# A change to a kernel

A Trainium2 kernel in Tile for eight cores. Each change is traced through the code before it is run; then its result is given, and at the end why.

## The inputs

From the reference program:

~~~python
kernel_name = 'mk_adj_ffn_d1_adj_r2_6ab273'
~~~

The reference program's inputs, by name, type and shape, before any split over the cores:

~~~text
x: bfloat16 [1354, 256]
adj: bfloat16 [1354, 1354]
L0_gnn_Wq: bfloat16 [256, 256]
L0_gnn_bq: bfloat16 [256]
L0_gnn_Wk: bfloat16 [256, 256]
L0_gnn_bk: bfloat16 [256]
L0_gnn_Wv: bfloat16 [256, 256]
L0_gnn_bv: bfloat16 [256]
L0_ffn_router_w: bfloat16 [256, 8]
L0_ffn_w1: bfloat16 [8, 256, 1024]
L0_ffn_b1: bfloat16 [8, 1024]
L0_ffn_w2: bfloat16 [8, 1024, 256]
L0_ffn_b2: bfloat16 [8, 256]
L0_ffn_gamma: bfloat16 [8, 256]
L0_ffn_beta: bfloat16 [8, 256]
~~~

## The kernel

This version passes the check below.

~~~python
import concourse.bass as bass
from concourse import mybir
from concourse.replica_groups import get_cc_xor_peer_info
AF = mybir.ActivationFunctionType
OP = mybir.AluOpType
AX = mybir.AxisListType
BF = mybir.dt.bfloat16
F32 = mybir.dt.float32
U32 = mybir.dt.uint32
ET = mybir.EngineType
N, D, F, E = 1354, 256, 1024, 8
NT = 11
TC = 170
HB = 85
C = 64
def input_shard_spec():
    return {}
def kernel(tc, ins, outs):
    nc = tc.nc
    with tc.sbuf_pool(name="sb", bufs=1) as sb, tc.psum_pool(name="ps", bufs=1) as ps:
        with tc.manual_schedule(engines={ET.PE, ET.DVE, ET.Activation, ET.Pool, ET.SP}):
            res, every = body(tc, nc, ins, sb, ps)
        gather(tc, nc, res, every, outs[0])
def gather(tc, nc, res, every, out):
    for h in range(2):
        nc.sync.dma_start(out=out[h * HB:(h + 1) * HB, :], in_=res[h][:])
    dup = 8 * TC - N
    with tc.collective(replica_groups=[list(range(8))], shared_outs=[t[:] for t in every], sems=2) as cc:
        for arm in tc.SwitchCoreId([ET.Pool], n=256):
            rank = arm.logical % 8
            if rank:
                to = get_cc_xor_peer_info(arm.logical, rank, node_id_4=arm.node_id_4)
                for h in range(2):
                    cc.remote_dma(every[h][:, rank - 1, :], res[h][:], remote_sem=cc.sems[h],
                                  pid=to.peer_pid, routing_id=to.peer_routing_id, dma_engine_mask=to.peer_dma_mask)
            else:
                inc = sum(get_cc_xor_peer_info(arm.logical + r, r, node_id_4=arm.node_id_4).peer_dma_mask.bit_count()
                          for r in range(1, 8))
                cc.wait_entry_barrier(synchronizes=[])
                for h in range(2):
                    cc.wait_inc(cc.sems[h], inc, acquire=[every[h][:]])
    rows = out[TC:7 * TC, :].rearrange("(r h p) d -> h p r d", h=2, p=HB)
    nc.sync.dma_start(out=rows[0], in_=every[0][:, :6, :])
    nc.scalar.dma_start(out=out[7 * TC:N - HB, :], in_=every[0][dup:, 6, :])
    nc.sync.dma_start(out=rows[1], in_=every[1][:, :6, :])
    nc.scalar.dma_start(out=out[N - HB:, :], in_=every[1][:, 6, :])
def body(tc, nc, ins, sb, ps):
    V, S, G, T = nc.vector, nc.scalar, nc.gpsimd, nc.tensor
    def st(shape, dt=F32, name=None, bufs=1):
        return sb.tile(shape, dt, name=name, tag=name, bufs=bufs)
    nbuf = {"A": 2, "B": 4, "C": 1, "D": 1}
    def pt(tag, dt=F32):
        w = 512 if dt == F32 else 1024
        return ps.tile([128, w], dt, name="ps_" + tag + ("f" if dt == F32 else "h"), tag=tag, bufs=nbuf[tag])
    x_sb = st([128, NT, D], BF, "x_sb")
    adj = st([HB, 2, N], BF, "adj")
    xo = st([HB, 2, D], BF, "xo")
    wq = st([128, 2, D], BF, "wq")
    wk = st([128, 2, D], BF, "wk")
    wv = st([128, 2, D], BF, "wv")
    ones = st([128, 512], BF, "ones")
    V.memset(ones[:], 1.0)
    V.memset(x_sb[64:128, NT - 1, :], 0.0)
    idf = st([128, 128], F32, "idf")
    G.memset(idf[:], 0.0)
    G.affine_select(out=idf[:], in_=idf[:], compare_op=OP.not_equal, fill=1.0, base=0,
                    pattern=[[-1, 128]], channel_multiplier=1)
    def ldx(a, b):
        nc.sync.dma_start(out=x_sb[:, a:b, :], in_=ins["x"][a * 128:b * 128, :].rearrange("(t p) d -> p t d", p=128))
    pid = nc.scalar.partition_id()
    start = nc.s_assert_within(pid * TC - (pid // 7) * (8 * TC - N), 0, N - TC,
                               skip_runtime_bounds_check_because="pid is in range(8)")
    S.dma_start(out=xo[:], in_=ins["x"][bass.ds(start, TC), :].rearrange("(h p) d -> p h d", p=HB))
    S.dma_start(out=adj[:], in_=ins["adj"][bass.ds(start, TC), :].rearrange("(h p) j -> p h j", p=HB))
    S.preload_act_table_set("natural_log_exp_and_others")
    ldx(0, 2)
    nc.sync.dma_start(out=wk[:], in_=ins["L0_gnn_Wk"].rearrange("(t p) d -> p t d", p=128))
    ldx(2, 5)
    nc.sync.dma_start(out=wq[:], in_=ins["L0_gnn_Wq"].rearrange("(t p) d -> p t d", p=128))
    ldx(5, 8)
    ldx(8, 10)
    nc.sync.dma_start(out=x_sb[:N - 1280, 10, :], in_=ins["x"][1280:N, :])
    rw = st([128, 2, E], BF, "rw")
    nc.sync.dma_start(out=rw[:], in_=ins["L0_ffn_router_w"].rearrange("(t p) e -> p t e", p=128))
    rows = st([64, 128], BF, "rows")
    nc.sync.dma_start(out=rows[:], in_=ins["L0_ffn_b1"].rearrange("e (t p) -> (e t) p", p=128))
    nc.sync.dma_start(out=wv[:], in_=ins["L0_gnn_Wv"].rearrange("(t p) d -> p t d", p=128))
    w1, w2 = [], []
    for e in range(E):
        w1.append(st([128, 2, F], BF, f"w1_{e}"))
        w2.append(st([128, 8, D], BF, f"w2_{e}"))
        nc.sync.dma_start(out=w1[e][:], in_=ins["L0_ffn_w1"][e].rearrange("(t p) f -> p t f", p=128))
        nc.sync.dma_start(out=w2[e][:], in_=ins["L0_ffn_w2"][e].rearrange("(t p) d -> p t d", p=128))
    epa = st([128, 1], F32, "epa")
    V.memset(epa[:], 1e-5)
    epb = st([128, 1], F32, "epb")
    V.memset(epb[:], 1e-6)
    onf = st([128, 128], F32, "onf")
    G.memset(onf[:], 1.0)
    idb = st([128, 128], BF, "idb")
    V.tensor_copy(out=idb[:], in_=idf[:])
    id2 = st([HB, HB], BF, "id2")
    V.tensor_scalar(out=id2[:], in0=idf[:HB, :HB], scalar1=2.0, scalar2=None, op0=OP.mult)
    bqc = st([128, 2], BF, "bqc")
    G.dma_start(out=bqc[:], in_=ins["L0_gnn_bq"].rearrange("(t p) -> p t", p=128))
    bvc = st([128, 2], BF, "bvc")
    G.dma_start(out=bvc[:], in_=ins["L0_gnn_bv"].rearrange("(t p) -> p t", p=128))
    bv = st([1, D], BF, "bv")
    G.dma_start(out=bv[:], in_=ins["L0_gnn_bv"].rearrange("(o d) -> o d", o=1))
    wb = [pt("D")]
    def W(n, cols=512):
        for _ in range(n):
            T.matmul(out=wb[0][:, :cols], lhsT=ones[:, :128], rhs=ones[:, :cols], start=True, stop=True,
                     skip_group_check=True)
    def rstd(o, var, eps):
        S.activation(out=o, in_=var, func=AF.Ln, bias=eps)
        S.activation(out=o, in_=o, func=AF.Exp, scale=-0.5)
    class LN:
        def __init__(self, src, n, parts, name):
            self.src, self.n, self.parts = src, n, parts
            self.bs = st([parts, n, 6], F32, name + "_bs")
            self.mv = st([parts, n, 2], F32, name + "_mv")
            self.rs = st([parts, n], F32, name + "_rs")
            self.nm = st([parts, n], F32, name + "_nm")
        def stat(self, *idx):
            for i in idx:
                V.bn_stats(out=self.bs[:, i, :], in_=self.src[:, i, :])
        def aggr(self):
            for i in range(self.n):
                V.bn_aggr(out=self.mv[:, i, :], in_=self.bs[:, i, :])
        def stats(self):
            self.stat(*range(self.n))
            self.aggr()
        def rstd(self):
            rstd(self.rs[:], self.mv[:, :, 1], epa[:self.parts, :])
        def nmr(self):
            G.tensor_tensor(out=self.nm[:], in0=self.mv[:, :, 0], in1=self.rs[:], op=OP.mult)
            G.tensor_scalar(out=self.nm[:], in0=self.nm[:], scalar1=-1.0, scalar2=None, op0=OP.mult)
        def norm(self, eng, out, i):
            if eng == "A":
                S.activation(out=out, in_=self.src[:, i, :], func=AF.Identity, bias=self.nm[:, i:i + 1],
                             scale=self.rs[:, i:i + 1])
            else:
                (V if eng == "V" else G).tensor_scalar(out=out, in0=self.src[:, i, :], scalar1=self.mv[:, i, 0:1],
                                                       scalar2=self.rs[:, i:i + 1], op0=OP.subtract, op1=OP.mult)
    xnT = st([128, 2, N], BF, "xnT")
    lgs = [LN(x_sb[:, 0:4, :], 4, 128, "ln0"), LN(x_sb[:, 4:8, :], 4, 128, "ln1"), LN(x_sb[:, 8:11, :], 3, 128, "ln2")]
    lg0, lg1, lg2 = lgs
    lgo = LN(xo, 2, HB, "lno")
    xno = st([HB, 2, D], BF, "xno")
    xnoT = st([128, 2, TC], BF, "xnoT")
    dg = [st([128, 128], BF, f"dg{t}") for t in range(NT)]
    def rsj(t):
        return lgs[t // 4].rs[:, t % 4:t % 4 + 1]
    def diag(t, eng):
        if eng == "A":
            S.activation(out=dg[t][:], in_=idb[:], func=AF.Copy, scale=rsj(t))
        else:
            (V if eng == "V" else G).tensor_scalar(out=dg[t][:], in0=idb[:], scalar1=rsj(t), scalar2=None, op0=OP.mult)
    def rows_of(t):
        return min(128, N - t * 128)
    def tr(a, n):
        p = pt("A")
        for i in range(n):
            m = rows_of(a + i)
            for dt in range(2):
                T.matmul(out=p[:, dt * 256 + i * 128:dt * 256 + i * 128 + m],
                         lhsT=x_sb[:m, a + i, dt * 128:(dt + 1) * 128], rhs=dg[a + i][:m, :m], start=True, stop=True)
        return p
    def ev(p, a, n, eng):
        m = min((a + n) * 128, N) - a * 128
        o = xnT[:, :, a * 128:a * 128 + m]
        i = p[:].rearrange("p (t j) -> p t j", t=2)[:, :, :m]
        V.tensor_copy(out=o, in_=i) if eng == "V" else S.copy(out=o, in_=i)
    def nmean(w, name):
        sm = st([128, 2], F32, name + "_s")
        jk = st([128, 2, D], BF, name + "_j")
        nm = st([128, 2], BF, name)
        for t in range(2):
            S.activation(out=jk[:, t, :], in_=w[:, t, :], func=AF.Copy, accum_out=sm[:, t:t + 1])
        S.mul(out=nm[:], in_=sm[:], mul=-1.0 / D)
        return nm
    W(8)
    nmk = nmean(wk, "nmk")
    lg0.stat(0, 1, 2)
    lgo.stats()
    lg0.stat(3)
    lg0.aggr()
    lgo.rstd()
    lg0.rstd()
    gm = st([128, 2, D], BF, "gm")
    pg = pt("C")
    for dt in range(2):
        for ot in range(2):
            l = wq[:, ot, dt * 128:(dt + 1) * 128]
            T.matmul(out=pg[:, dt * D:(dt + 1) * D], lhsT=l, rhs=wk[:, ot, :], start=(ot == 0), stop=False)
            T.matmul(out=pg[:, dt * D:(dt + 1) * D], lhsT=l, rhs=nmk[:, ot:ot + 1].to_broadcast([128, D]),
                     start=False, stop=(ot == 1))
    W(2)
    for h in range(2):
        lgo.norm("V", xno[:, h, :], h)
    S.mul(out=gm[:], in_=pg[:].rearrange("p (t d) -> p t d", t=2), mul=1.0 / 16)
    lg1.stat(0)
    p = pt("B", BF)
    for h in range(2):
        for dt in range(2):
            T.transpose(out=p[:, dt * 256 + h * 86:dt * 256 + h * 86 + HB],
                        in_=xno[:, h, dt * 128:(dt + 1) * 128], identity=idb[:HB, :HB])
    diag(0, "V")
    diag(1, "V")
    diag(2, "A")
    diag(3, "A")
    p0 = tr(0, 2)
    for h in range(2):
        V.tensor_copy(out=xnoT[:, :, h * HB:(h + 1) * HB],
                      in_=p[:, :512].rearrange("p (t i) -> p t i", t=2)[:, :, h * 86:h * 86 + HB])
    ev(p0, 0, 2, "A")
    pc = pt("B")
    for dt in range(2):
        for ot in range(2):
            o = pc[:, 16 + dt:17 + dt]
            T.matmul(out=o, lhsT=wk[:, ot, dt * 128:(dt + 1) * 128], rhs=bqc[:, ot:ot + 1], start=(ot == 0), stop=False)
            T.matmul(out=o, lhsT=nmk[:, ot:ot + 1].to_broadcast([128, 128]), rhs=bqc[:, ot:ot + 1], start=False,
                     stop=(ot == 1))
    W(2)
    p1 = tr(2, 2)
    ev(p1, 2, 2, "A")
    tT = st([128, 2, TC], BF, "tT")
    ptt = [pt("C"), pt("B")]
    for dt2 in range(2):
        for dt in range(2):
            T.matmul(out=ptt[dt2][:, :TC], lhsT=gm[:, dt, dt2 * 128:(dt2 + 1) * 128],
                     rhs=xnoT[:, dt, :], start=(dt == 0), stop=(dt == 1))
    for dt in range(2):
        T.matmul(out=pc[:, 0:E], lhsT=ones[:, :128], rhs=rw[:, dt, :], start=(dt == 0), stop=(dt == 1))
    T.matmul(out=pc[:, 64:128], lhsT=rows[:], rhs=idb[:64, :64], start=True, stop=True)
    kb = st([128, 2], F32, "kb")
    V.tensor_scalar(out=kb[:], in0=pc[:, 16:18], scalar1=1.0 / 16, scalar2=None, op0=OP.mult)
    lg1.stat(1)
    for dt in range(2):
        V.tensor_scalar(out=tT[:, dt, :], in0=ptt[dt][:, :TC], scalar1=kb[:, dt:dt + 1], scalar2=None, op0=OP.add)
    lg1.stat(2, 3)
    lg1.aggr()
    lg1.rstd()
    diag(4, "A")
    diag(5, "A")
    diag(6, "G")
    diag(7, "G")
    lg2.stats()
    rwc = st([128, 2, E], F32, "rwc")
    rwp = st([128, 2, 2, E], BF, "rwp")
    for dt in range(2):
        V.scalar_tensor_tensor(out=rwc[:, dt, :], in0=pc[:, 0:E], scalar=-1.0 / D, in1=rw[:, dt, :],
                               op0=OP.mult, op1=OP.add)
    bcol = st([128, 64], F32, "bcol")
    groups = [(0, 512), (512, 1024), (1024, N)]
    sc = {}
    mxs = st([HB, 2, 3], F32, "mxs")
    nmx = st([HB, 2], F32, "nmx")
    def sadj(h, b, tag="B"):
        j0, j1 = groups[b]
        p = sc[h, b] = pt(tag)
        T.matmul(out=p[:HB, :j1 - j0], lhsT=id2[:], rhs=adj[:, h, j0:j1], start=True, stop=False)
    def scores(h, b):
        j0, j1 = groups[b]
        for dt in range(2):
            T.matmul(out=sc[h, b][:HB, :j1 - j0], lhsT=tT[:, dt, h * HB:(h + 1) * HB], rhs=xnT[:, dt, j0:j1],
                     start=False, stop=(dt == 1))
    def smax(h, b):
        j0, j1 = groups[b]
        V.tensor_reduce(out=mxs[:, h, b:b + 1], in_=sc[h, b][:HB, :j1 - j0], axis=AX.X, op=OP.max)
    def neg(h):
        V.tensor_reduce(out=nmx[:, h:h + 1], in_=mxs[:, h, :], axis=AX.X, op=OP.max, negate=True)
    sadj(0, 0)
    scores(0, 0)
    sadj(1, 0)
    scores(1, 0)
    p2 = tr(4, 2)
    p3 = tr(6, 2)
    sadj(0, 1)
    smax(0, 0)
    smax(1, 0)
    ev(p2, 4, 2, "A")
    ev(p3, 6, 2, "A")
    S.copy(out=bcol[:], in_=pc[:, 64:128])
    lg2.rstd()
    diag(8, "A")
    diag(9, "G")
    diag(10, "G")
    p4 = tr(8, 2)
    scores(0, 1)
    sadj(1, 1)
    scores(1, 1)
    ev(p4, 8, 2, "A")
    p5 = tr(10, 1)
    ev(p5, 10, 1, "A")
    smax(0, 1)
    smax(1, 1)
    sadj(0, 2, "D")
    sadj(1, 2, "C")
    scores(0, 2)
    scores(1, 2)
    smax(0, 2)
    neg(0)
    smax(1, 2)
    neg(1)
    nmv = nmean(wv, "nmv")
    G.tensor_copy(out=rwp[:, :, 0, :], in_=rwc[:])
    G.tensor_tensor(out=rwp[:, :, 1, :], in0=rwc[:], in1=rwp[:, :, 0, :], op=OP.subtract)
    b1r = st([128, E, 128], BF, "b1r")
    G.memset(b1r[:], 0.0)
    G.dma_start(out=b1r[0:4, :, :], in_=ins["L0_ffn_b1"][:, :F // 2].rearrange("e (t p) -> t e p", p=128))
    gam = st([E, D], BF, "gam")
    G.dma_start(out=gam[:], in_=ins["L0_ffn_gamma"][:, :])
    rows2 = st([16, 128], BF, "rows2")
    G.dma_start(out=rows2[:], in_=ins["L0_ffn_b2"].rearrange("e (t p) -> (e t) p", p=128))
    bet = st([E, D], BF, "bet")
    G.dma_start(out=bet[:], in_=ins["L0_ffn_beta"][:, :])
    eq = st([128, 4, 128], BF, "eq")
    G.affine_select(out=eq[:], in_=ones[:, :].rearrange("p (q r) -> p q r", q=4), compare_op=OP.is_ge, fill=0.0,
                    base=0, pattern=[[128, 4], [1, 128]], channel_multiplier=-C)
    G.affine_select(out=eq[:], in_=eq[:], compare_op=OP.is_ge, fill=0.0, base=C - 1,
                    pattern=[[-128, 4], [-1, 128]], channel_multiplier=C)
    tri = st([HB, HB], BF, "tri")
    G.affine_select(out=tri[:], in_=ones[:HB, :HB], compare_op=OP.is_ge, fill=0.0, base=0,
                    pattern=[[1, HB]], channel_multiplier=-1)
    ioe = st([HB, E], F32, "ioe")
    G.iota(ioe[:], pattern=[[1, E]], base=0, channel_multiplier=0, allow_small_or_imprecise_dtypes=True)
    iot = st([HB, C, E], BF, "iot")
    G.iota(iot[:], pattern=[[1, C], [0, E]], base=1, channel_multiplier=0, allow_small_or_imprecise_dtypes=True)
    every = [st([HB, 7, D], BF, f"every{h}") for h in range(2)]
    for t in every:
        G.memset(t[:], 0.0)
    pw = pt("A", BF)
    for dt in range(2):
        for h in range(2):
            T.transpose(out=pw[:, dt * 256 + h * 86:dt * 256 + h * 86 + HB],
                        in_=xo[:, h, dt * 128:(dt + 1) * 128], identity=idb[:HB, :HB])
    pvt = pt("A")
    for dt in range(2):
        for ot in range(2):
            o = pvt[:, dt * D + ot * 128:dt * D + (ot + 1) * 128]
            T.matmul(out=o, lhsT=wv[:, ot, dt * 128:(dt + 1) * 128], rhs=idb[:], start=True, stop=False)
            T.matmul(out=o, lhsT=nmv[:, ot:ot + 1].to_broadcast([128, 128]), rhs=idb[:], start=False, stop=True)
    xoT = st([128, 2, 172], BF, "xoT")
    S.copy(out=xoT[:], in_=pw[:, :512].rearrange("p (t i) -> p t i", t=2)[:, :, :172])
    wvT = st([128, 2, D], BF, "wvT")
    S.copy(out=wvT[:], in_=pvt[:].rearrange("p (t d) -> p t d", t=2))
    pv = pt("A")
    for dt in range(2):
        for ot in range(2):
            for k in range(2):
                o = pv[:, dt * E:(dt + 1) * E]
                T.matmul(out=o, lhsT=wv[:, ot, dt * 128:(dt + 1) * 128], rhs=rwp[:, ot, k, :],
                         start=(ot == 0 and k == 0), stop=False, skip_group_check=True)
                T.matmul(out=o, lhsT=nmv[:, ot:ot + 1].to_broadcast([128, 128]), rhs=rwp[:, ot, k, :],
                         start=False, stop=(ot == 1 and k == 1), skip_group_check=True)
    for h in range(2):
        for dt in range(2):
            for k in range(2):
                o = pv[:HB, 256 + h * E:256 + (h + 1) * E]
                T.matmul(out=o, lhsT=bvc[:, dt:dt + 1].to_broadcast([128, HB]), rhs=rwp[:, dt, k, :],
                         start=(dt == 0 and k == 0), stop=False, skip_group_check=True)
                T.matmul(out=o, lhsT=xoT[:, dt, h * 86:h * 86 + HB], rhs=rwp[:, dt, k, :],
                         start=False, stop=(dt == 1 and k == 1), skip_group_check=True)
    pvs = st([128, 2, 2 * E], F32, "pvs")
    S.copy(out=pvs[:, 0, :], in_=pv[:, 0:2 * E])
    S.copy(out=pvs[:HB, 1, :], in_=pv[:HB, 256:256 + 2 * E])
    wvr = st([128, 2, 2, E], BF, "wvr")
    wvp = pvs[:, 0, :].rearrange("p (t e) -> p t e", t=2)
    G.tensor_copy(out=wvr[:, :, 0, :], in_=wvp)
    G.tensor_tensor(out=wvr[:, :, 1, :], in0=wvp, in1=wvr[:, :, 0, :], op=OP.subtract)
    P = st([HB, 2, N], BF, "P")
    PT = st([128, NT, TC], BF, "PT")
    rsum = st([HB, 2, 3], F32, "rsum")
    for h, b in ((0, 0), (0, 1), (1, 0), (1, 1), (0, 2), (1, 2)):
        j0, j1 = groups[b]
        S.activation(out=P[:, h, j0:j1], in_=sc[h, b][:HB, :j1 - j0], func=AF.Exp, bias=nmx[:, h:h + 1],
                     accum_out=rsum[:, h, b:b + 1])
    pu = []
    prev = None
    def uacc(ts):
        for t in ts:
            m = rows_of(t)
            for dt in range(2):
                T.matmul(out=pu[dt][:, :TC], lhsT=x_sb[:m, t, dt * 128:(dt + 1) * 128], rhs=PT[:m, t, :],
                         start=(t == 0), stop=(t == NT - 1))
    for ts in ((0, 1), (2, 3), (4, 5), (6, 7), (8, 9), (10,)):
        p = pt("A", BF)
        for h in range(2):
            for i, t in enumerate(ts):
                m = rows_of(t)
                T.transpose(out=p[:m, i * 256 + h * 86:i * 256 + h * 86 + HB], in_=P[:, h, t * 128:t * 128 + m],
                            identity=idb[:HB, :HB])
        for i, t in enumerate(ts):
            m = rows_of(t)
            V.tensor_scalar(out=PT[:m, t, :].rearrange("p (h i) -> p h i", h=2),
                            in0=p[:m, i * 256:i * 256 + 172].rearrange("p (h i) -> p h i", h=2)[:, :, :HB],
                            scalar1=rsj(t)[:m], scalar2=None, op0=OP.mult)
        if prev is None:
            pu += [pt("B"), pt("B")]
        else:
            uacc(prev)
        prev = ts
    acc = pt("D")
    for h in range(2):
        T.matmul(out=acc[:HB, h * D:(h + 1) * D], lhsT=ones[0:1, :HB], rhs=bv[:], start=(h == 0), stop=False,
                 skip_group_check=True)
        T.matmul(out=acc[:HB, h * D:(h + 1) * D], lhsT=idb[:HB, :HB], rhs=xo[:, h, :], start=False, stop=False,
                 skip_group_check=True)
    uacc(prev)
    wb[0] = pt("A")
    rsi = st([HB, 2], F32, "rsi")
    V.tensor_reduce(out=rsi[:], in_=rsum[:], axis=AX.X, op=OP.add)
    V.reciprocal(out=rsi[:], in_=rsi[:])
    uT = st([128, 2, TC], BF, "uT")
    V.tensor_copy(out=uT[:, 0, :], in_=pu[0][:, :TC])
    S.copy(out=uT[:, 1, :], in_=pu[1][:, :TC])
    pla, px = pt("B"), pt("B")
    for h in range(2):
        for dt in range(2):
            for k in range(2):
                T.matmul(out=pla[:HB, h * E:(h + 1) * E], lhsT=uT[:, dt, h * HB:(h + 1) * HB],
                         rhs=wvr[:, dt, k, :], start=(dt == 0 and k == 0), stop=(dt == 1 and k == 1),
                         skip_group_check=True)
    for h in range(2):
        for dt in range(2):
            T.matmul(out=px[:HB, h * D:(h + 1) * D], lhsT=uT[:, dt, h * HB:(h + 1) * HB], rhs=wvT[:, dt, :],
                     start=(dt == 0), stop=(dt == 1))
    at = st([HB, 2, D], BF, "at")
    pl = st([HB, 2 * E], F32, "pl")
    for h in range(2):
        V.scalar_tensor_tensor(out=pl[:, h * E:(h + 1) * E], in0=pla[:HB, h * E:(h + 1) * E], scalar=rsi[:, h:h + 1],
                               in1=pvs[:HB, 1, h * E:(h + 1) * E], op0=OP.mult, op1=OP.add)
        S.activation(out=at[:, h, :], in_=px[:HB, h * D:(h + 1) * D], func=AF.Copy, scale=rsi[:, h:h + 1])
        T.matmul(out=acc[:HB, h * D:(h + 1) * D], lhsT=idb[:HB, :HB], rhs=at[:, h, :],
                 start=False, stop=(h == 1), skip_group_check=True)
    x1 = acc[:HB, :].rearrange("p (h d) -> p h d", h=2)
    lx = LN(x1, 2, HB, "lx")
    v8 = st([HB, 2, 8], F32, "v8")
    i8 = st([HB, 2, 8], U32, "i8")
    for h in range(2):
        V.max(out=v8[:, h, :], in_=pl[:HB, h * E:(h + 1) * E])
    for h in range(2):
        V.max_index(out=i8[:, h, :], in_max=v8[:, h, :], in_values=pl[:HB, h * E:(h + 1) * E])
    mk = st([HB, 2, 2, E], BF, "mk")
    V.tensor_tensor(out=mk[:], in0=ioe[:].unsqueeze(1).unsqueeze(1).to_broadcast([HB, 2, 2, E]),
                    in1=i8[:, :, 0:2].rearrange("p h k -> p k h").unsqueeze(3).to_broadcast([HB, 2, 2, E]),
                    op=OP.is_equal)
    ms = st([HB, 2, E], BF, "ms")
    V.tensor_tensor(out=ms[:], in0=mk[:, 0], in1=mk[:, 1], op=OP.add)
    lx.stats()
    lx.rstd()
    W(1)
    pp = pt("A")
    T.matmul(out=pp[:HB, 0:E], lhsT=tri[:], rhs=ms[:, 0, :], start=True, stop=True)
    T.matmul(out=pp[:HB, E:2 * E], lhsT=tri[:], rhs=ms[:, 1, :], start=True, stop=False)
    T.matmul(out=pp[:HB, E:2 * E], lhsT=ones[:HB, :HB], rhs=ms[:, 0, :], start=False, stop=True)
    W(3)
    pm = st([HB, 2, E], BF, "pm")
    V.tensor_tensor(out=pm[:], in0=pp[:HB, :2 * E].rearrange("p (h e) -> p h e", h=2), in1=ms[:], op=OP.mult)
    sel = st([HB, 2, C, E], BF, "sel")
    def mksel(h):
        V.tensor_tensor(out=sel[:, h], in0=iot[:], in1=pm[:, h, :].unsqueeze(1).to_broadcast([HB, C, E]),
                        op=OP.is_equal)
    mksel(0)
    V.scalar_tensor_tensor(out=lx.nm[:], in0=lx.mv[:, :, 0], scalar=-1.0, in1=lx.rs[:], op0=OP.mult, op1=OP.mult)
    xf = st([HB, 2, D], BF, "xf")
    lx.norm("A", xf[:, 0, :], 0)
    mksel(1)
    lx.norm("A", xf[:, 1, :], 1)
    gamb = st([128, 4, D], BF, "gamb")
    for q2 in range(2):
        p = pt("B")
        for k in range(2):
            T.matmul(out=p[:, k * D:(k + 1) * D], lhsT=eq[:E, 2 * q2 + k, :], rhs=gam[:], start=True, stop=True)
        S.copy(out=gamb[:, 2 * q2:2 * q2 + 2, :], in_=p[:].rearrange("p (t d) -> p t d", t=2))
    W(4)
    p2c = pt("C")
    T.matmul(out=p2c[:, :16], lhsT=rows2[:], rhs=idb[:16, :16], start=True, stop=True)
    b2c = st([128, 16], F32, "b2c")
    S.copy(out=b2c[:], in_=p2c[:, :16])
    xs = st([128, 2, E, C], BF, "xs")
    for dt in range(2):
        p = pt("B")
        for h in range(2):
            T.matmul(out=p[:], lhsT=xf[:, h, dt * 128:(dt + 1) * 128], rhs=sel[:, h].rearrange("p c e -> p (c e)"),
                     start=(h == 0), stop=(h == 1))
        i = p[:].rearrange("p (c e) -> p e c", e=E)
        for e0 in (0, 4):
            if dt == 0:
                V.tensor_copy(out=xs[:, dt, e0:e0 + 4], in_=i[:, e0:e0 + 4])
            else:
                S.copy(out=xs[:, dt, e0:e0 + 4], in_=i[:, e0:e0 + 4])
    xsb = st([128, 2, E, C], BF, "xsb")
    for dt in range(2):
        G.tensor_tensor(out=xsb[:, dt], in0=xs[:, dt],
                        in1=b2c[:].rearrange("p (e t) -> p t e", t=2)[:, dt, :].unsqueeze(2).to_broadcast([128, E, C]),
                        op=OP.add)
    dl = st([HB, 2], F32, "dl")
    V.tensor_tensor(out=dl[:], in0=v8[:, :, 1], in1=v8[:, :, 0], op=OP.subtract)
    V.tensor_tensor(out=dl[:], in0=dl[:], in1=lx.rs[:], op=OP.mult)
    g2 = st([HB, 2, 2], F32, "g2")
    ex = st([HB, 2], F32, "ex")
    S.activation(out=ex[:], in_=dl[:], func=AF.Exp)
    V.tensor_scalar(out=dl[:], in0=ex[:], scalar1=1.0, scalar2=None, op0=OP.add)
    V.reciprocal(out=g2[:, 0, :], in_=dl[:])
    V.tensor_tensor(out=g2[:, 1, :], in0=ex[:], in1=g2[:, 0, :], op=OP.mult)
    wm = st([HB, 2, 2, E], F32, "wm")
    G.tensor_tensor(out=wm[:], in0=mk[:], in1=g2[:].unsqueeze(3).to_broadcast([HB, 2, 2, E]), op=OP.mult)
    wt = st([HB, 2, E], BF, "wt")
    G.tensor_tensor(out=wt[:], in0=wm[:, 0], in1=wm[:, 1], op=OP.add)
    ws = st([HB, 2, E, C], BF, "ws")
    for h in range(2):
        G.tensor_tensor(out=ws[:, h], in0=sel[:, h].rearrange("p c e -> p e c"),
                        in1=wt[:, h, :].unsqueeze(2).to_broadcast([HB, E, C]), op=OP.mult)
    hTs, pzs, zts = {}, {}, {}
    def Hst(e):
        hT = hTs[e] = st([128, 8, C], BF, "hT", bufs=3)
        pa, pb = pt("B"), pt("B")
        for ft in range(4, 8):
            for dt in range(2):
                T.matmul(out=pa[:, (ft - 4) * C:(ft - 3) * C], lhsT=w1[e][:, dt, ft * 128:(ft + 1) * 128],
                         rhs=xs[:, dt, e, :], start=(ft == 4 and dt == 0), stop=(ft == 7 and dt == 1))
        T.matmul(out=pb[:, :4 * C], lhsT=b1r[:, e, :], rhs=eq[:, 0:2, :].rearrange("p q r -> p (q r)"),
                 start=True, stop=False)
        for ft in range(4):
            for dt in range(2):
                T.matmul(out=pb[:, ft * C:(ft + 1) * C], lhsT=w1[e][:, dt, ft * 128:(ft + 1) * 128],
                         rhs=xs[:, dt, e, :], start=False, stop=(ft == 3 and dt == 1))
        for ft in range(4, 8):
            S.activation(out=hT[:, ft, :], in_=pa[:, (ft - 4) * C:(ft - 3) * C], func=AF.Relu,
                         bias=bcol[:, e * 8 + ft:e * 8 + ft + 1])
        V.tensor_scalar(out=hT[:, 0:4, :], in0=pb[:, :4 * C].rearrange("p (t c) -> p t c", c=C),
                        scalar1=0.0, scalar2=None, op0=OP.max)
    def Zst(e):
        q, e2 = divmod(e, 2)
        if e2 == 0:
            pzs[q] = pt("A")
        pz, hT = pzs[q], hTs[e]
        for ft in range(8):
            for dt in range(2):
                o = dt * 128 + e2 * C
                T.matmul(out=pz[:, o:o + C], lhsT=w2[e][:, ft, dt * 128:(dt + 1) * 128], rhs=hT[:, ft, :],
                         start=(e2 == 0 and ft == 0 and dt == 0), stop=(e2 == 1 and dt == 1 and ft == 7))
        if e2 == 1:
            zT = zts[q] = st([128, 2, 2, C], BF, "zT", bufs=2)
            V.tensor_tensor(out=zT[:], in0=pz[:, :256].rearrange("p (t e c) -> p t e c", t=2, e=2),
                            in1=xsb[:, :, e - 1:e + 1, :], op=OP.add)
    zgs = {}
    def Tst(q):
        z = pt("C" if q % 2 == 0 else "B")
        zT = zts[q]
        for dt in range(2):
            T.matmul(out=z[:, dt * 128:(dt + 1) * 128], lhsT=zT[:, dt].rearrange("p e c -> p (e c)"), rhs=idb[:],
                     start=True, stop=True)
        for h in range(2):
            T.matmul(out=z[:, 256 + h * HB:256 + (h + 1) * HB],
                     lhsT=ws[:, h, 2 * q:2 * q + 2, :].rearrange("p e c -> p (e c)"), rhs=idb[:HB, :HB],
                     start=True, stop=True)
        bs = st([128, 6], F32, "zbs", bufs=2)
        mv = st([128, 2], F32, "zmv", bufs=2)
        V.bn_stats(out=bs[:], in_=z[:, :D])
        V.bn_aggr(out=mv[:], in_=bs[:])
        zgs[q] = z, mv
    def Rst(q):
        z, mv = zgs[q]
        rs = st([128, 1], F32, "zrs", bufs=2)
        rstd(rs[:], mv[:, 1:2], epb[:])
        zg = st([128, D], BF, "zg", bufs=2)
        V.scalar_tensor_tensor(out=zg[:], in0=z[:, :D], scalar=mv[:, 0:1], in1=gamb[:, q, :],
                               op0=OP.subtract, op1=OP.mult)
        wsT = st([128, TC], BF, "wsT", bufs=2)
        S.activation(out=wsT[:], in_=z[:, 256:256 + TC], func=AF.Copy, scale=rs[:])
        zgs[q] = zg, wsT
    def ACC(q):
        zg, wsT = zgs[q]
        for h in range(2):
            T.matmul(out=acc[:HB, h * D:(h + 1) * D], lhsT=wsT[:, h * HB:(h + 1) * HB], rhs=zg[:],
                     start=False, stop=(q == 3), skip_group_check=True)
    W(1)
    Hst(0)
    Hst(1)
    Zst(0)
    p = pt("C")
    for h in range(2):
        T.matmul(out=p[:E, h * HB:(h + 1) * HB], lhsT=wt[:, h, :], rhs=idb[:HB, :HB], start=True, stop=True)
    wtT = st([E, TC], BF, "wtT")
    S.copy(out=wtT[:], in_=p[:E, :TC])
    Hst(2)
    Zst(1)
    for h in range(2):
        T.matmul(out=acc[:HB, h * D:(h + 1) * D], lhsT=wtT[:, h * HB:(h + 1) * HB], rhs=bet[:],
                 start=False, stop=False, skip_group_check=True)
    Hst(3)
    Zst(2)
    Tst(0)
    Hst(4)
    Rst(0)
    Zst(3)
    Hst(5)
    Zst(4)
    ACC(0)
    Tst(1)
    Hst(6)
    Rst(1)
    Zst(5)
    Hst(7)
    Zst(6)
    ACC(1)
    Tst(2)
    Zst(7)
    Rst(2)
    Tst(3)
    Rst(3)
    ACC(2)
    ACC(3)
    res = [st([HB, D], BF, f"res{h}") for h in range(2)]
    V.tensor_copy(out=res[0][:], in_=acc[:HB, :D])
    S.copy(out=res[1][:], in_=acc[:HB, D:])
    return res, every
~~~

## The check

Each version is built for the chip and then run in the instruction-level simulator with its race detector on. The run must end, and the outputs must be finite and agree with the reference within bounds. A version can fail by a data race, a semaphore race, a deadlock, NaN or inf, wrong values, a read of memory that it has not written, or a refusal by the build. The simulator fills memory that was never written with NaN and refuses most reads of bytes that still belong to an earlier tile. Tile gives a tile its slot at its first write; tiles of one tag take their slots in the order in which the code first writes them, while other ready work may be reordered; a deadlock over slots is found when the kernel is built.

## Change 1, to the kernel above

~~~diff
--- before.py
+++ after.py
@@ -215,44 +215,37 @@
         V.tensor_copy(out=xnoT[:, :, h * HB:(h + 1) * HB],
                       in_=p[:, :512].rearrange("p (t i) -> p t i", t=2)[:, :, h * 86:h * 86 + HB])
     ev(p0, 0, 2, "A")
-    pc = pt("B")
+    pk = pt("B")
     for dt in range(2):
         for ot in range(2):
-            o = pc[:, 16 + dt:17 + dt]
+            o = pk[:, dt:dt + 1]
             T.matmul(out=o, lhsT=wk[:, ot, dt * 128:(dt + 1) * 128], rhs=bqc[:, ot:ot + 1], start=(ot == 0), stop=False)
             T.matmul(out=o, lhsT=nmk[:, ot:ot + 1].to_broadcast([128, 128]), rhs=bqc[:, ot:ot + 1], start=False,
                      stop=(ot == 1))
-    W(2)
-    p1 = tr(2, 2)
-    ev(p1, 2, 2, "A")
+    kb = st([128, 2], F32, "kb")
+    V.tensor_scalar(out=kb[:], in0=pk[:, 0:2], scalar1=1.0 / 16, scalar2=None, op0=OP.mult)
     tT = st([128, 2, TC], BF, "tT")
     ptt = [pt("C"), pt("B")]
     for dt2 in range(2):
         for dt in range(2):
             T.matmul(out=ptt[dt2][:, :TC], lhsT=gm[:, dt, dt2 * 128:(dt2 + 1) * 128],
                      rhs=xnoT[:, dt, :], start=(dt == 0), stop=(dt == 1))
-    for dt in range(2):
-        T.matmul(out=pc[:, 0:E], lhsT=ones[:, :128], rhs=rw[:, dt, :], start=(dt == 0), stop=(dt == 1))
-    T.matmul(out=pc[:, 64:128], lhsT=rows[:], rhs=idb[:64, :64], start=True, stop=True)
-    kb = st([128, 2], F32, "kb")
-    V.tensor_scalar(out=kb[:], in0=pc[:, 16:18], scalar1=1.0 / 16, scalar2=None, op0=OP.mult)
+    p1 = tr(2, 2)
     lg1.stat(1)
-    for dt in range(2):
-        V.tensor_scalar(out=tT[:, dt, :], in0=ptt[dt][:, :TC], scalar1=kb[:, dt:dt + 1], scalar2=None, op0=OP.add)
+    S.activation(out=tT[:, 1, :], in_=ptt[1][:, :TC], func=AF.Identity, bias=kb[:, 1:2])
+    V.tensor_scalar(out=tT[:, 0, :], in0=ptt[0][:, :TC], scalar1=kb[:, 0:1], scalar2=None, op0=OP.add)
+    ev(p1, 2, 2, "A")
     lg1.stat(2, 3)
     lg1.aggr()
     lg1.rstd()
+    lg2.stats()
     diag(4, "A")
     diag(5, "A")
-    diag(6, "G")
-    diag(7, "G")
-    lg2.stats()
-    rwc = st([128, 2, E], F32, "rwc")
-    rwp = st([128, 2, 2, E], BF, "rwp")
-    for dt in range(2):
-        V.scalar_tensor_tensor(out=rwc[:, dt, :], in0=pc[:, 0:E], scalar=-1.0 / D, in1=rw[:, dt, :],
-                               op0=OP.mult, op1=OP.add)
-    bcol = st([128, 64], F32, "bcol")
+    diag(6, "V")
+    diag(7, "V")
+    lg2.rstd()
+    diag(8, "G")
+    diag(9, "G")
     groups = [(0, 512), (512, 1024), (1024, N)]
     sc = {}
     mxs = st([HB, 2, 3], F32, "mxs")
@@ -278,21 +271,17 @@
     p2 = tr(4, 2)
     p3 = tr(6, 2)
     sadj(0, 1)
-    smax(0, 0)
-    smax(1, 0)
     ev(p2, 4, 2, "A")
     ev(p3, 6, 2, "A")
-    S.copy(out=bcol[:], in_=pc[:, 64:128])
-    lg2.rstd()
-    diag(8, "A")
-    diag(9, "G")
-    diag(10, "G")
+    smax(0, 0)
+    diag(10, "V")
+    smax(1, 0)
+    scores(0, 1)
     p4 = tr(8, 2)
-    scores(0, 1)
+    p5 = tr(10, 1)
     sadj(1, 1)
     scores(1, 1)
     ev(p4, 8, 2, "A")
-    p5 = tr(10, 1)
     ev(p5, 10, 1, "A")
     smax(0, 1)
     smax(1, 1)
@@ -300,11 +289,22 @@
     sadj(1, 2, "C")
     scores(0, 2)
     scores(1, 2)
+    pc = pt("A")
+    for dt in range(2):
+        T.matmul(out=pc[:, 0:E], lhsT=ones[:, :128], rhs=rw[:, dt, :], start=(dt == 0), stop=(dt == 1))
+    T.matmul(out=pc[:, 8:72], lhsT=rows[:], rhs=idb[:64, :64], start=True, stop=True)
+    pcs = st([128, 72], F32, "pcs")
+    S.copy(out=pcs[:], in_=pc[:, :72])
+    bcol = pcs[:, 8:72]
+    rwc = st([128, 2, E], F32, "rwc")
+    rwp = st([128, 2, 2, E], BF, "rwp")
     smax(0, 2)
     neg(0)
     smax(1, 2)
     neg(1)
     nmv = nmean(wv, "nmv")
+    G.tensor_scalar(out=pcs[:, 0:E], in0=pcs[:, 0:E], scalar1=-1.0 / D, scalar2=None, op0=OP.mult)
+    G.tensor_tensor(out=rwc[:], in0=rw[:], in1=pcs[:, 0:E].unsqueeze(1).to_broadcast([128, 2, E]), op=OP.add)
     G.tensor_copy(out=rwp[:, :, 0, :], in_=rwc[:])
     G.tensor_tensor(out=rwp[:, :, 1, :], in0=rwc[:], in1=rwp[:, :, 0, :], op=OP.subtract)
     b1r = st([128, E, 128], BF, "b1r")
@@ -343,9 +343,9 @@
             T.matmul(out=o, lhsT=wv[:, ot, dt * 128:(dt + 1) * 128], rhs=idb[:], start=True, stop=False)
             T.matmul(out=o, lhsT=nmv[:, ot:ot + 1].to_broadcast([128, 128]), rhs=idb[:], start=False, stop=True)
     xoT = st([128, 2, 172], BF, "xoT")
-    S.copy(out=xoT[:], in_=pw[:, :512].rearrange("p (t i) -> p t i", t=2)[:, :, :172])
+    V.tensor_copy(out=xoT[:], in_=pw[:, :512].rearrange("p (t i) -> p t i", t=2)[:, :, :172])
     wvT = st([128, 2, D], BF, "wvT")
-    S.copy(out=wvT[:], in_=pvt[:].rearrange("p (t d) -> p t d", t=2))
+    V.tensor_copy(out=wvT[:], in_=pvt[:].rearrange("p (t d) -> p t d", t=2))
     pv = pt("A")
     for dt in range(2):
         for ot in range(2):
@@ -364,8 +364,8 @@
                 T.matmul(out=o, lhsT=xoT[:, dt, h * 86:h * 86 + HB], rhs=rwp[:, dt, k, :],
                          start=False, stop=(dt == 1 and k == 1), skip_group_check=True)
     pvs = st([128, 2, 2 * E], F32, "pvs")
-    S.copy(out=pvs[:, 0, :], in_=pv[:, 0:2 * E])
-    S.copy(out=pvs[:HB, 1, :], in_=pv[:HB, 256:256 + 2 * E])
+    V.tensor_copy(out=pvs[:, 0, :], in_=pv[:, 0:2 * E])
+    V.tensor_copy(out=pvs[:HB, 1, :], in_=pv[:HB, 256:256 + 2 * E])
     wvr = st([128, 2, 2, E], BF, "wvr")
     wvp = pvs[:, 0, :].rearrange("p (t e) -> p t e", t=2)
     G.tensor_copy(out=wvr[:, :, 0, :], in_=wvp)
~~~

### Trace

1. The diff, in order.
 - Hunk 1a: `pc` (tag B) becomes `pk`, columns 0:2 only; `kb` is read at once from `pk[:, 0:2]`; a `W(2)` goes.
 - Hunk 1b: `p1 = tr(2, 2)` moves behind the `ptt` matmuls; the router-sum and `rows` matmuls leave this place; `tT[:, 1]` moves to ScalarE, and `ev(p1...)` follows.
 - Hunk 1c: `lg2.stats()` and `lg2.rstd()` move up; diags 6 and 7 go to V, 8 and 9 to G; `rwc`, `rwp`, `bcol` leave.
 - Hunk 2: `smax(0, 0)`, `diag(10, "V")`, `smax(1, 0)`, `scores(0, 1)`, `p4`, `p5` are reordered.
 - Hunk 3: a new `pc = pt("A")`, SBUF `pcs` [128,72]; `bcol = pcs[:, 8:72]`; `rwc` is computed on GpSimd.
 - Hunks 4 and 5: `xoT`, `wvT`, `pvs` evacuations move from ScalarE to VectorE.

2. `pk`. For dt=0 the group on column 0 runs ot=0 start, three more matmuls, stop; then dt=1 starts on column 1. The Trainium skill's PSUM page says a starting matmul clears bits of the whole bank and leaves data. Column 0 is finished by then, so its sum stays. `kb` reads columns 0 and 1, both written. `bqc` arrives by the G DMA and `nmk` from ScalarE, both traced earlier. Legal and complete.

3. Is there a cycle around `ptt`? PE order is now `p` transposes, tr(0,2), pk, ptt[0], ptt[1], tr(2,2).
 - V order: both norms, `lg1.stat(0)`, diag 0, diag 1, two xnoT copies, kb, `lg1.stat(1)`, tT0.
 - S order: gm, diag 2, diag 3, ev p0, tT1, ev p1.
 ptt[0] needs tag C, held by `pg` until the `gm` copy on S, which comes before anything waiting for ptt. ptt needs xnoT, which needs only `p`, already behind on PE. kb waits for pk, earlier on PE. tr(2,2) needs dg2 and dg3, ahead of ev p0 on S; ev p0 needs tr(0,2), ahead of pk. Each wait points to something earlier in every queue.

4. The ScalarE tT: `S.activation(out=tT[:, 1, :], in_=ptt[1][:, :TC], func=AF.Identity, bias=kb[:, 1:2])`. Input is fp32 PSUM [128,170], output bf16 SBUF, bias [128,1] fp32 SBUF. The Trainium skill's ScalarE page gives func(scale*in+bias), so the value is ptt+kb as before. Identity is a function `norm("A")` already uses beside Ln and Exp. Meanwhile V reads ptt[0], a different tile in a different bank, so no bank is shared.

5. Tag B, four slots. First writes: p, pk, ptt[1], sc00, sc10, sc01, sc11, then the two pu.
 - p, pk, ptt[1], sc00 fill four.
 - sc10 needs p, freed by the xnoT copies.
 - sc01 needs pk, freed by kb.
 - sc11 needs ptt[1], freed by tT1 on S.
 All these readers precede smax and ev p2 on their queues. The pu pair waits for the exps as before. Before the change `pc` held its slot until the `bcol` copy; now pk is released earlier. No slot shortage.

6. Tags C and D. C: pg, ptt[0], sc(1,2); the last needs tT0 on V, which precedes smax(0,0). D: the warm-up tile is last written by the remaining `W(2)` after `pg`, then `sadj(0, 2, "D")`. The later W calls use `wb[0] = pt("A")`. Dropping a W(2) removes only writes nobody reads.

7. Tag A, two slots: p0, p1, p2, p3, p4, p5, pc, pw, pvt, pv, then the P transposes.
 - p2 needs ev p0; p3 needs ev p1; p4 needs ev p2; p5 needs ev p3.
 - pc needs ev p4; pw needs ev p5; pvt needs the `pcs` copy; pv needs the xoT copy on V.
 - The first P transpose tile needs the wvT copy on V; the next needs both pvs copies.
 S order is ev p2, ev p3, ev p4, ev p5, pcs copy, nmean(wv), exps. Can p5 block ev p4? p5 sits on PE behind p4 and before sadj(1,1); it needs dg10 and ev p3, not ev p4. ev p3 needs only tr(6,2). It closes.

8. Diags in their new places. V runs `lg1.aggr()`, `lg2.stats()`, diag 6, diag 7. Diag 6 needs lg1.rs, from `lg1.rstd()` on S, which needs the aggr already past. `lg2.rstd()` on S, behind diag 4 and 5, needs lg2.stats, which V runs ahead of diag 6. Diags 8 and 9 on G need lg2.rs. `diag(10, "V")` is between smax(0,0) and smax(1,0); smax(0,0) needs scores(0,0), which PE issued before tr(4,2). tr(10,1) waits for diag 10, and nothing V does before it waits for tr(10,1). Indices: rsj(10) is lgs[2].rs[:, 2:3], valid for n=3. G's diag operands are SBUF only.

9. `scores(0, 1)` before p4 reads xnT 512:1024, written by ev p2 and ev p3, both ahead in the code. scores(*,2) read 1024:1354, written by ev p4 (256 columns) and ev p5 (74), also ahead in the code.

10. New `pc`. Columns 0:8 accumulate over two dt with start and stop; then the rows transpose [64,128] against idb[:64,:64] gives 128x64 in 8:72. The second start clears only bits. `S.copy(out=pcs[:], in_=pc[:, :72])` reads exactly columns 0:72, all written. rw and rows come from sync DMAs issued early.

11. GpSimd on `pcs`: both instructions touch SBUF, so the ban on GpSimd reading PSUM is kept. The in-place scale covers 0:8; bcol is 8:72, disjoint. Its index `bcol[:, e * 8 + ft:...]` reaches at most column 63, inside 64. Value: rw - sum/256; 1/256 is a power of two, so splitting the multiply from the add adds no rounding. `unsqueeze(1).to_broadcast([128, 2, E])` matches in0 [128,2,8]. These Pool reads after Pool writes on the same partitions need a wait or an explicit drain too, and Tile, which tracks the tiles, adds the waits.

12. V evacuations. xoT reads 172 columns per dt while each transpose writes 85: are columns 85 and 171 unwritten? The Trainium skill's PSUM page says a 2-byte transpose writes word pairs, a last slot without partner paired with zero; starts 0, 86, 256, 342 are even, so columns 85 and 171 become zero. The matmuls read only 0:85 and 86:171 anyway. pvs: columns 0:16 over 128 partitions, 256:272 over HB, written by the groups on pv.

13. V order against a cycle: smax(0,2), neg0, smax(1,2), neg1, xoT, wvT, pvs, then PT. pvs waits for pv, which needs rwp on G (from pcs), nmv on S and xoT. S runs nmean(wv) before the exps, and the exps need nmx, already past on V. P transposes follow pv on PE. No queue waits on its own later entry. SBUF growth is 32 bytes of payload (288 for pcs against 256 for the old bcol).

14. Weighing. The riskiest new access is the tag A chain with the extra `pc` and the V evacuations; it closes because `S.copy(out=pcs[:], in_=pc[:, :72])` precedes nmean(wv) and the exps on S, and `V.tensor_copy(out=xoT[:]...` precedes all PT work. No bank sharing, unwritten read or altered value was found. The forecast is a pass.

Verdict before the run: it passes the check (chance of passing: 92 in 100).

### Result

The version passed the check.

## Why change 1 passed

A near version read memory that it had not written, or went out of bounds:

~~~text
concourse.bass_interp.WorkerFailure: Worker process crashed during simulation: 1 (exit code 1), 2 (exit code 1), 3 (exit code 1), 4 (exit code 1), 5 (exit code 1), 6 (exit code 1), 7 (exit code 1), 8 (exit code 1)
Worker 1 raised RuntimeError: Attempt to read data for psum tensor ps_Af_377 (id: 19) accessed memory that's potentially conflicting with
- ps_Af_353 (line 54, id: 14)
(The other workers' errors are in this exception's `raised`, and on stderr.)
~~~

From that version to this one:

~~~diff
--- before.py
+++ after.py
@@ -293,8 +293,8 @@
     for dt in range(2):
         T.matmul(out=pc[:, 0:E], lhsT=ones[:, :128], rhs=rw[:, dt, :], start=(dt == 0), stop=(dt == 1))
-    T.matmul(out=pc[:, 64:128], lhsT=rows[:], rhs=idb[:64, :64], start=True, stop=True)
-    pcs = st([128, 128], F32, "pcs")
-    S.copy(out=pcs[:], in_=pc[:, :128])
-    bcol = pcs[:, 64:128]
+    T.matmul(out=pc[:, 8:72], lhsT=rows[:], rhs=idb[:64, :64], start=True, stop=True)
+    pcs = st([128, 72], F32, "pcs")
+    S.copy(out=pcs[:], in_=pc[:, :72])
+    bcol = pcs[:, 8:72]
     rwc = st([128, 2, E], F32, "rwc")
     rwp = st([128, 2, 2, E], BF, "rwp")
~~~

The easiest place to break is the evacuation of the new `pc` tile, taken from tag A, whose two slots hold earlier transposes. One copy now serves two consumers: `S.copy(out=pcs[:], in_=pc[:, :72])`. The router sums write columns 0:8 and `T.matmul(out=pc[:, 8:72], ...)` writes the next 64, so all 72 columns read were written under this tile.

The near version placed the second result at `pc[:, 64:128]` and copied `pc[:, :128]`. Columns 8:64, 56 in all, were read without being written by this tile. The message names `ps_Af_377` as conflicting with `ps_Af_353`. Likely these are `pc` and `p4`, two tiles earlier in the tag; the message does not print the source names. The deciding rule, from the check's text and the message, is that most reads, a ScalarE copy's like this one among them, may not touch bytes that still belong to an earlier tile. Those 56 columns would have gone into `pcs`, but neither `pcs[:, 0:E]` nor `bcol` uses them; the effect on a chip was not run.

Before change 1 the gaps were harmless, because separate reads took `pc[:, 0:E]`, `pc[:, 16:18]` and `pc[:, 64:128]`, each written.

The moved work also fits the slots: `pc` waits for `ev(p4, 8, 2, "A")`, which precedes the `pcs` copy on ScalarE.

The trace in hindsight. Step 10 decided it: the copy reads "exactly columns 0:72, all written", which the near version's message shows to be the live risk. Step 14 ranks the tag A chain above that read, though both close. Recounted: 8 + 64 = 72 columns; highest `bcol` index 7*8 + 7 = 63; last `xnT` part 256 + 74 columns; 288 against 256 bytes. The pass settles, for the build, the slot order of steps 5 to 7 and, for the simulator, the read of columns 85 and 171 in step 12.

To carry over. When several small PSUM results are packed into one reused tile and evacuated by a single copy, check that the writes of that tile cover every column the copy reads, including gaps no consumer uses.
